# A change to a kernel

A Trainium2 kernel in raw Bass. Each change is traced through the code before it is run; then its result is given, and at the end why.

## The inputs

The reference program's inputs, by name, type and shape:

~~~text
L0_attn_x: float32 [1, 4096, 256]
L0_attn_ln_gamma: float32 [256]
L0_attn_ln_beta: float32 [256]
L0_attn_W_up: float32 [256, 256]
L0_attn_b_up: float32 [256]
L0_attn_conv_w: float32 [128, 1, 3]
L0_attn_conv_b: float32 [128]
L0_attn_W_delta: float32 [128, 128]
L0_attn_b_delta: float32 [128]
L0_attn_W_B: float32 [128, 64]
L0_attn_W_C: float32 [128, 64]
L0_attn_A_log: float32 [128, 64]
L0_attn_D: float32 [128]
L0_attn_W_down: float32 [128, 256]
L0_attn_b_down: float32 [256]
L0_ffn_gate: float32 [256, 8]
L0_ffn_experts_w1: float32 [8, 256, 1024]
L0_ffn_experts_w2: float32 [8, 1024, 256]
L0_ffn_experts_w3: float32 [8, 256, 1024]
~~~

## The kernel

This version passes the check below. Parts that the changes do not touch are left out, as marked.

~~~python
from contextlib import ExitStack
import numpy as np
import concourse.bass as bass
from concourse import mybir
P = 128
T, D, E, I, N = 4096, 256, 8, 1024, 64
NT = T // P
CH = 512
NC = T // CH
TC = CH // P
# ... lines 11 to 24 stand in the diff
TR = 4
H_RING, P_RING, B_RING, D_RING = 8, 8, 2, 4
EARLY_SETS, SETS = 3, 7
YH_RING = 6
EPS = 1e-5
F32, F32R, I32, U32 = mybir.dt.float32, mybir.dt.float32r, mybir.dt.int32, mybir.dt.uint32
# ... lines 31 to 54 stand in the diff
            for h in range(2):
# ... lines 56 to 63 stand in the diff
    by_pair[PAIR_COUNT] = [("down", NC - 1, 0), ("down", NC - 1, 1)]
# ... lines 65 to 71 stand in the diff
    work = [[] for _ in range(PAIR_COUNT)]
# ... lines 73 to 79 stand in the diff
                      dvec, w_dn, b_dn, gate, w_all, c_ident, c_upper, c_pick, c_win, c_first,
                      c_start, c_token, out):
    with ExitStack() as ctx:
        def sb(name, shape, dt=F32):
            return ctx.enter_context(nc.sbuf_tensor(name, shape, dt))
# ... lines 85 to 91 stand in the diff
        b_rep = sb("b_rep", [P, T])
        c_rep = sb("c_rep", [P, NC, CH + 2])
        spare = sb("spare", [P, 7, CH])
        wring = sb("wring", [P, KS, WROW])
        arena = sb("arena", [P, 24 * CH])
        stack = sb("stack", [P, 2, 2, CH], F32R)
        pick = sb("pick", [P, 2 * QUADS, P], F32R)
        sr = sb("sr", [P, 2, CH])
# ... lines 100 to 119 stand in the diff
        wbc = sb("wbc", [P, 2, P])
        wdn = sb("wdn", [P, D])
        vec = sb("vec", [P, 12])
        half = sb("half", [P, 5])
# ... lines 124 to 128 left out
        row_i = sb("row_i", [P, TILES], I32)
        new_i = sb("new_i", [P, TILES], I32)
# ... lines 131 to 133 left out
        ones, first, start, token = (hid[:, 3, a:b] for a, b in ((0, P), (P, P + E), (P + E, P + E + TILES),
                                                                 (P + E + TILES, P + E + TILES + NT)))
        gsb = hid[:, 3, 2 * P - 2 * E:2 * P].rearrange("p (h e) -> p h e", h=2)
        w_in = ue[:, :, 0:P]
# ... lines 138 to 144 stand in the diff
        stat = ring[:, 14, 0:6 * NT].rearrange("p (n k) -> p n k", k=6)
        mv = ring[:, 14, 192:192 + 2 * NT].rearrange("p (n k) -> p n k", k=2)
        rs, ve, root, ve2, root2 = (ring[:, 14, 256 + NT * k:256 + NT * (k + 1)] for k in range(5))
        def small(k, n=NT * E):
            return ring[:, 16 + k // 2, (k % 2) * 256:(k % 2) * 256 + n]
        def columns(b):
# ... lines 151 to 157 stand in the diff
            return range(EARLY + 2 * s, min(EARLY + 2 * s + 2, BATCHES))
        def stage(name):
            return spare[:, dict(thl=0, hi=0, thr=1, du=1, u=2, cv=3, ex=3, ln=4, lo=4, dlt=5, wm=6)[name], :]
        def of_chunk(rep, c, at):
            return rep[:, :, :].rearrange("p c t -> p (c t)")[:, c * (CH + 2) + at:c * (CH + 2) + at + CH]
# ... lines 163 to 180 left out
        banks = [ctx.enter_context(nc.psum_tensor(f"bank{i}", [P, 512], F32)) for i in range(8)]
        a_bank, du_bank, y_bank = banks[0:2], banks[2:4], banks[4]
        gu_bank, o_bank = banks[5:7], banks[7]
        def last_bank(c, h):
            return banks[2 * (c % 2) + h]
        def bank_of(turn):
            return gu_bank[NUMBER[turn] % 2]
        def product_bank(c, kind):
            return bank_of((kind, c, 0)) if c else banks[dict(conv=3, delta=0, b=1, c=2)[kind]]
        s_x = [sem(f"s_x{i}") for i in range(4)]
        s_first, s_cst, s_ones, s_mask, s_pick, s_xst = (sem(k) for k in ("s_first", "s_cst", "s_ones", "s_mask", "s_pick", "s_xst"))
        s_setup, s_aneg, s_norm1, s_yh, s_stat, s_root = (sem(k) for k in ("s_setup", "s_aneg", "s_norm1", "s_yh", "s_stat", "s_root"))
        s_xtr, s_xev, s_ytr, s_yev = (sem(k) for k in ("s_xtr", "s_xev", "s_ytr", "s_yev"))
# ... lines 194 to 200 stand in the diff
        s_dl = [sem(f"s_dl{i}") for i in range(D_RING)]
        s_sel, s_exp, s_bm, s_scan = (sem(k) for k in ("s_sel", "s_exp", "s_bm", "s_scan"))
        s_carry, s_hc, s_red, s_gated = (sem(k) for k in ("s_carry", "s_hc", "s_red", "s_gated"))
        s_dn, s_add, s_bias = (sem(k) for k in ("s_dn", "s_add", "s_bias"))
        s_w = [sem(f"s_w{i}") for i in range(KS)]
        s_xg, s_tr = sem("s_xg"), sem("s_tr")
        s_gu, s_xgT, s_th, s_gt, s_ue, s_hid = (sem(k) for k in ("s_gu", "s_xgT", "s_th", "s_gt", "s_ue", "s_hid"))
        s_o, s_oev = sem("s_o"), sem("s_oev")
        s_res = sem("s_res")
        s_ld = [sem(f"s_ld{k}") for k in range(NC)]
        s_again = sem("s_again")
        s_st = [sem(f"s_st{k}") for k in range(4)]
        s_f, s_tf, s_mix, s_fin = (sem(k) for k in ("s_f", "s_tf", "s_mix", "s_fin"))
        CONSTS = 19
        KD, KS_P = 5, 6
        STORES = 16 * 3
        def ge(eng, s, n):
            if n > 0:
                eng.wait_ge(s, n)
        block = ctx.enter_context(nc.Block())
        @block.sync
        def _(sp):
            sp.dma_start(ident[:, :], c_ident).then_inc(s_first, 16)
            sp.dma_start(gsb[:, :, :], gate.rearrange("(h p) e -> p h e", p=P)).then_inc(s_first, 16)
            sp.dma_start(token[:, :], c_token).then_inc(s_first, 16)
# ... lines 226 to 228 left out
            for dst, src in ((cpick, c_pick), (upper, c_upper), (win[:, :], c_win.rearrange("(c n) w -> n c w", c=2)),
# ... lines 230 to 236 left out
                sp.dma_start(dst, src).then_inc(s_cst, 16)
            for q in range(4):
                sp.wait_ge(s_norm1, 2 * q + 2)
                sp.dma_start(xn_d[1024 * q:1024 * q + 1024, :].rearrange("(n p) c -> p n c", p=P),
                             xn[:, 8 * q:8 * q + 8, :]).then_inc(s_xst, 16)
            def store_parts(c):
                sp.wait_ge(s_dlt, (c + 1) * KD)
                sp.dma_start(delta_d[:, cols(c)], stage("dlt")).then_inc(s_partd, 16)
                for n, name in enumerate(("hi", "lo")):
                    sp.dma_start(parts_d[n, :, cols(c)], stage(name)).then_inc(s_partd, 16)
            def load_stack(c):
                sp.wait_ge(s_partd, STORES * (c + 1))
                ge(sp, s_sel, PAIRS * (c - 1))
# ... lines 250 to 266 stand in the diff
                    sp.dma_start(result_rows(c, m),
                                 results[m * T + c * CH:m * T + (c + 1) * CH, :].rearrange("(n p) c -> p n c", p=P)
                                 ).then_inc(s_ld[c], 16)
            store_parts(0)
            load_stack(0)
            for s in range(PAIR_COUNT):
                c, at = s // PAIRS, s % PAIRS
                for name, cc, r in WORK[s]:
                    if name == "store":
                        store_parts(cc)
                    elif name == "stack":
                        load_stack(cc)
# ... lines 279 to 291 stand in the diff
                    sp.wait_ge(s_bm, (NC - 1) * PAIRS)
                    sp.wait_ge(s_hc, (NC - 1) * PAIRS)
                    sp.wait_ge(s_partd, STORES * NC)
                    sp.wait_ge(s_red, QUADS * (NC - 1) + 1)
                    for c in range(NC):
                        sp.dma_start(x_again[c], x[0, cols(c), :].rearrange("(n p) c -> p n c", p=P)).then_inc(s_again, 16)
            sp.wait_ge(s_gated, NC)
            sp.wait_ge(s_carry, NC * QUADS)
            for c in range(EARLY_SETS, SETS):
                load_results(c)
            for c in range(NC):
                sp.wait_ge(s_fin, 2 * c + 2)
                sp.dma_start(out[0, cols(c), :].rearrange("(n p) c -> p n c", p=P), out_rows(c)).then_inc(s_st[c % 4], 16)
                if c + SETS < NC:
                    load_results(c + SETS)
            for k in range(4):
                sp.wait_ge(s_st[k], 16 * NC // 4)
        @block.gpsimd
        def _(pool):
            pool.wait_ge(s_mask, 2)
            pool.wait_ge(s_cst, 16 * CONSTS)
            chosen = cpick.rearrange("p (a c) -> p a c", c=2).unsqueeze(2).broadcast_to([P, QUADS, N, 2])
            for part in range(2):
                ins = pool.tensor_scalar(pick[:, part * QUADS:(part + 1) * QUADS, :].rearrange("p a (n c) -> p a n c", c=2),
                                         chosen, mask[:, part:part + 1], None, ALU.mult)
# ... lines 317 to 333 stand in the diff
                    pool.wait_ge(s_bcev, 2 * c + 2)
                pool.wait_ge(s_scan, s + 1)
                ge(pool, s_red, (s - P_RING) // 4 + 1)
                pool.tensor_tensor(p_ring[:, s % P_RING, :], h_ring[:, s % H_RING, :], of_chunk(c_rep, c, 2),
                                   ALU.mult).then_inc(s_hc, 1)
            def bias_rows(c):
# ... lines 340 to 359 stand in the diff
                    if turn == "rows" and i + 1 < TILES:
                        gather_rows(i + 1)
                    elif turn == "step":
                        hidden(i, k)
            def silu_of_left(c):
                pool.wait_ge(s_sig, c + 1)
                if c:
                    pool.wait_ge(s_red, QUADS * (c - 1) + 1)
                pool.tensor_tensor(stage("u"), stage("thl"), stage("cv"), ALU.mult).then_inc(s_u, 1)
            def gate_of_right(c):
                pool.wait_ge(s_sig, c + 1)
                ge(pool, s_dn, 2 * (c - 1))
                pool.tensor_tensor(sr[:, c % 2, :], stage("thr"), b_rep[:, cols(c)], ALU.mult).then_inc(s_sr, 1)
            def delta_sum(c, part):
                base = KD * c
                if part == 0:
                    pool.wait_ge(s_sp, KS_P * c + 5)
                    pool.tensor_tensor(stage("dlt"), stage("dlt"), stage("ln"), ALU.add).then_inc(s_dlt, 1)
                elif part == 1:
                    pool.wait_ge(s_sp, KS_P * c + 6)
                    pool.tensor_tensor(stage("wm"), stage("wm"), stage("ex"), ALU.subtract).then_inc(s_dlt, 1)
                elif part == 2:
                    pool.wait_ge(s_dlt, base + 2)
                    pool.tensor_tensor(stage("dlt"), stage("dlt"), stage("wm"), ALU.subtract).then_inc(s_dlt, 1)
                else:
                    pool.wait_ge(s_dlt, base + 3)
                    pool.wait_ge(s_u, c + 1)
                    pool.tensor_tensor(stage("du"), stage("dlt"), stage("u"), ALU.mult).then_inc(s_dlt, 1)
            def low_part(c):
                pool.wait_ge(s_hi, c + 1)
                pool.tensor_tensor(stage("lo").bitcast(F32R), stage("du"), stage("hi"), ALU.subtract).then_inc(s_dlt, 1)
# ... lines 391 to 398 left out
            for s in range(PAIR_COUNT):
# ... lines 400 to 410 left out
                for name, c, r in WORK[s]:
# ... lines 412 to 416 left out
                        delta_sum(c, r)
                    elif name == "low":
                        low_part(c)
# ... lines 420 to 425 stand in the diff
        @block.scalar
        def _(act):
            for q in range(4):
# ... lines 429 to 457 left out
            def evict_halves(c):
                left, right = (banks[2], banks[3]) if c == 0 else (o_bank, gu_bank[0])
                act.wait_ge(s_lr, c + 1)
                act.activation(c_rep[:, c, 2:CH + 2], left[:, :], ACT.Identity, bias=vec[:, 4:5])
                if c < NC - 1:
                    act.activation(c_rep[:, c + 1, 0:2], left[:, CH - 2:CH], ACT.Identity, bias=vec[:, 4:5])
# ... lines 464 to 470 stand in the diff
                act.activation(stage("thl"), stage("cv"), ACT.Tanh)
                act.activation(stage("thr"), b_rep[:, cols(c)], ACT.Tanh).then_inc(s_tanh, 1)
            def sigmoids(c):
                act.wait_ge(s_tanh, c + 1)
                act.activation(stage("thl"), stage("thl"), ACT.Identity, bias=1.0)
                act.activation(stage("thr"), stage("thr"), ACT.Identity, bias=1.0).then_inc(s_sig, 1)
            def softplus(c, part):
                if part == 0:
                    act.wait_ge(s_dp, c + 1)
                    act.activation(stage("ex"), product_bank(c, "delta")[:, :], ACT.Abs, bias=vec[:, 10:11]).then_inc(s_sp, 1)
                    act.activation(stage("dlt"), product_bank(c, "delta")[:, :], ACT.Relu, bias=vec[:, 10:11]).then_inc(s_sp, 1)
                elif part == 1:
                    act.wait_ge(s_sp, KS_P * c + 1)
                    act.activation(stage("ex"), stage("ex"), ACT.Exp, scale=-1.0).then_inc(s_sp, 1)
                elif part == 2:
                    act.wait_ge(s_sp, KS_P * c + 3)
                    act.activation(stage("wm"), stage("ex"), ACT.Identity, bias=1.0).then_inc(s_sp, 1)
                    act.activation(stage("ln"), stage("ex"), ACT.Ln, bias=1.0).then_inc(s_sp, 1)
                else:
                    act.wait_ge(s_sp, KS_P * c + 4)
                    act.activation(stage("wm"), stage("wm"), ACT.Identity, bias=-1.0).then_inc(s_sp, 1)
            def high_part(c):
                act.wait_ge(s_dlt, KD * c + 4)
                act.activation(stage("hi").bitcast(F32R), stage("du"), ACT.Copy).then_inc(s_hi, 1)
            def evict_b(c):
                act.wait_ge(s_bc, 2 * c + 1)
                act.wait_ge(s_sr, c + 1)
                act.activation(b_rep[:, cols(c)], product_bank(c, "b")[:, :], ACT.Copy).then_inc(s_bcev, 1)
            def evict_c(c):
                act.wait_ge(s_bc, 2 * c + 2)
                act.activation(of_chunk(c_rep, c, 2), product_bank(c, "c")[:, :], ACT.Copy).then_inc(s_bcev, 1)
            def load_delta(s):
                c, ch = s // PAIRS, 32 * (s % 4) + 2 * ((s % PAIRS) // 4)
                if s % PAIRS == 0:
                    act.wait_ge(s_partd, STORES * (c + 1))
                ge(act, s_exp, s - D_RING + 1)
                act.dma_start(dl_ring[:, s % D_RING, :], delta_d[ch:ch + 2, cols(c)].unsqueeze(0).broadcast_to([N, 2, CH])
# ... lines 508 to 531 stand in the diff
                act.activation(carry[:, 4 * k:4 * k + 4], h_ring[:, r:r + 4, CH - 1], ACT.Copy).then_inc(s_carry, 1)
            def turns(here):
# ... lines 534 to 541 stand in the diff
                        evict_b(i)
                    elif turn == "c":
                        evict_c(i)
                    elif turn == "step":
# ... lines 546 to 552 stand in the diff
            evict_columns(0)
            evict_halves(0)
            scale_rows(2)
# ... lines 556 to 577 left out
            for s in range(PAIR_COUNT):
# ... lines 579 to 582 left out
                act.activation(a_bank[s % 2][:, :], dl_ring[:, s % D_RING, :], ACT.Exp,
                               scale=a_neg[:, s % PAIRS:s % PAIRS + 1]).then_inc(s_exp, 1)
# ... lines 585 to 596 left out
                        high_part(c)
                if s % 4 == 1 and s >= 5:
                    save_carry((s - 5) // 4)
# ... lines 600 to 605 stand in the diff
                act.wait_ge(s_f, c + 1)
                ge(act, s_fin, 2 * (c - 1))
                for h in range(2):
                    act.activation(last_bank(c, h)[:, :].rearrange("p (n c) -> p n c", c=D),
                                   half_rows(result_rows(c, 0), h), ACT.Tanh, scale=0.5).then_inc(s_tf, 1)
        @block.vector
        def _(v):
# ... lines 613 to 619 left out
            v.tensor_reduce(quarter[:, :], ident[:, :].rearrange("p (r k) -> p r k", k=32), AX.X, ALU.max).then_inc(s_mask, 1)
# ... lines 621 to 651 left out
            v.tensor_tensor(mask[:, :], quarter[:, 0:2], quarter[:, 2:4], ALU.add).then_inc(s_mask, 1)
# ... lines 653 to 657 left out
            v.tensor_scalar(half[:, 4:5], vec[:, 5:6], 0.5, None, ALU.mult).then_inc(s_setup, 1)
# ... lines 659 to 665 left out
            v.tensor_scalar(a_neg[:, :], a_neg[:, :], -1.0, None, ALU.mult).then_inc(s_setup, 1)
# ... lines 667 to 678 left out
            apart, ratio = small(3, NT), small(4, NT)
# ... lines 680 to 690 left out
            v.tensor_tensor(apart, m2, m1, ALU.subtract).then_inc(s_rex, 1)
            v.tensor_tensor(msk.rearrange("p (e n) -> p n e", n=NT), ne(hot1), ne(hot2), ALU.add).then_inc(s_cnt, 1)
# ... lines 693 to 696 left out
            v.wait_ge(s_cnt, 2)
            v.wait_ge(s_ones, 1)
            link(v.tensor_tensor_scan(out=incl, data0=small(11), data1=banks[7][:, 256:512], initial=0.0,
# ... lines 700 to 706 stand in the diff
            link(v.tensor_scalar(pad, need, float(SLOT), None, ALU.mult))
            link(v.tensor_tensor_scan(out=ends, data0=ones[:, 0:E], data1=pad, initial=0.0, op0=ALU.mult, op1=ALU.add))
            link(v.tensor_tensor(shift, ends, pad, ALU.subtract))
# ... lines 710 to 718 stand in the diff
            whole = ring[:, 17, 320:320 + 2 * NT].rearrange("p (k n) -> p k n", k=2).bitcast(U32)
            link(v.tensor_copy(whole, slot_hi))
            link(v.tensor_scalar(whole, whole, P - 1, None, ALU.bitwise_and))
# ... lines 722 to 728 left out
            for k in range(2):
                ins = v.tensor_scalar(goal[:, k, :], token[:, :], float(k * T + 1), None, ALU.add)
            ins.then_inc(s_slot, 1)
# ... lines 732 to 748 stand in the diff
                                       op0=ALU.add, op1=ALU.add).then_inc(s_placed, 1)
                v.wait_ge(s_placed, 3)
                v.tensor_copy(dest[:, :], place[:, :]).then_inc(s_placed, 1)
                v.wait_ge(s_placed, 4)
# ... lines 753 to 760 stand in the diff
            link(v.tensor_scalar(new, te2, float(E), None, ALU.is_lt))
            link(v.tensor_copy(live_i[:, :], new))
            link(v.tensor_scalar(te2, te2, float(E - 1), float(KS), ALU.min, ALU.mult))
# ... lines 764 to 766 left out
            v.tensor_copy(new_i[:, :], new).then_inc(s_table, 1)
            v.wait_ge(s_table, 1)
            def mult(s):
# ... lines 770 to 774 left out
                v.tensor_tensor(b_ring[:, s % B_RING, :], du_bank[s % 2][:, :], b_rep[:, cols(c)], ALU.mult).then_inc(s_bm, 1)
            def scan(s):
# ... lines 777 to 779 left out
                ge(v, s_hc, s - H_RING + 1)
                ge(v, s_carry, (s - H_RING) // 4 + 1)
                v.tensor_tensor_scan(out=h_ring[:, s % H_RING, :], data0=a_bank[s % 2][:, :],
# ... lines 783 to 800 stand in the diff
                rows = xn[:, c * TC + 2 * h:c * TC + 2 * h + 2, 0:D]
                v.tensor_tensor(rows, rows, bank_of(("down", c, h))[:, :].rearrange("p (n c) -> p n c", c=D), ALU.add
                                ).then_inc(s_add, 1)
            for s in range(PAIR_COUNT):
# ... lines 805 to 812 left out
                c, at = s // PAIRS, s % PAIRS
                if c and at == 5:
                    gate_chunk(c - 1)
                if s:
# ... lines 817 to 822 stand in the diff
            def mix(c):
                chain = [last_bank(c, h)[:, :].rearrange("p (n c) -> p n c", c=D) for h in range(2)]
                v.wait_ge(s_add, 2 * c + 2)
                ge(v, s_st[c % 4], 16 * (c // 4))
                for h in range(2):
                    v.wait_ge(s_tf, 2 * c + h + 1)
                    v.scalar_tensor_tensor(out=chain[h], in0=chain[h], scalar=1.0, in1=half_rows(result_rows(c, 0), h),
                                           op0=ALU.add, op1=ALU.mult).then_inc(s_mix, 1)
                for h in range(2):
                    v.wait_ge(s_mix, 4 * c + h + 1)
                    v.scalar_tensor_tensor(out=chain[h], in0=chain[h], scalar=0.5,
                                           in1=half_rows(xn[:, c * TC:(c + 1) * TC, :], h),
                                           op0=ALU.mult, op1=ALU.mult).then_inc(s_mix, 1)
                for h in range(2):
                    v.wait_ge(s_mix, 4 * c + h + 3)
                    v.tensor_tensor(half_rows(out_rows(c), h), chain[h], half_rows(x_again[c], h), ALU.add).then_inc(s_fin, 1)
# ... lines 839 to 845 left out
        def _(pe):
# ... lines 847 to 866 left out
            def transpose_y(c):
# ... lines 868 to 872 left out
                else:
                    pe.wait_ge(s_lrev, c)
# ... lines 875 to 885 left out
            def product(c, kind):
                if kind == "conv":
                    pe.wait_ge(s_lrev, c + 1)
# ... lines 889 to 891 left out
                    ins.then_inc(s_cv, 1)
                    return
                if kind == "delta":
                    pe.wait_ge(s_u, c + 1)
                w = wdl[:, :] if kind == "delta" else wbc[:, "bc".index(kind), :]
                pe.matmul(product_bank(c, kind)[:, :], w, stage("u"), start=True, stop=True).then_inc(s_dp if kind == "delta" else s_bc, 1)
# ... lines 898 to 906 left out
            pe.wait_ge(s_lrev, 1)
            for kind in ("conv", "delta", "b", "c"):
                product(0, kind)
            def place_batch(b):
# ... lines 911 to 917 stand in the diff
            for b in range(EARLY):
                place_batch(b)
            pe.wait_ge(s_pick, 1)
            pe.wait_ge(s_table, 1)
            live = {}
            def if_live(tile, products, bank, done):
# ... lines 924 to 930 left out
                with pe.Else():
                    pe.matmul(bank[:, 0:2], ident[:, :], ident[:, 0:2], start=True, stop=True).then_inc(done, 1)
            def reduce_quad(q):
# ... lines 934 to 937 left out
                if i == 0:
                    ge(pe, s_gated, q // QUADS)
                    pe.wait_ge(s_u, q // QUADS + 1)
                    pe.matmul(y_bank[:, :], taps[:, 3, :], stage("u"), start=True, stop=False, skip_group_check=True)
                for g in range(4):
                    ins = pe.matmul(y_bank[32 * g:32 * g + 32, :], win[:, 30 - 2 * i:62 - 2 * i],
                                    p_ring[:, (4 * q + g) % P_RING, :], start=False, stop=(i == QUADS - 1),
                                    skip_group_check=True)
                ins.then_inc(s_red, 1)
            def down(c, h):
                pe.wait_ge(s_gated, c + 1)
                for n in range(2):
                    ins = pe.matmul(bank_of(("down", c, h))[:, n * D:(n + 1) * D], sr[:, c % 2, (2 * h + n) * P:(2 * h + n + 1) * P],
# ... lines 951 to 987 stand in the diff
                c, g, i16 = s // PAIRS, s % 4, (s % PAIRS) // 4
                if s % PAIRS == 0:
                    pe.wait_ge(s_stack[c % 2], 32 * (c // 2 + 1))
# ... lines 991 to 994 left out
            def bank_free(n):
                if n < 2:
                    pe.wait_ge(s_lrev, NC)
# ... lines 998 to 1010 stand in the diff
                    pe.wait_ge(s_bcev, 2 * t + 1 + "bc".index(kind))
            def turns(here):
# ... lines 1013 to 1019 stand in the diff
                        transpose_rows(t)
                    elif kind == "step":
                        gate_and_up(t, k)
# ... lines 1023 to 1041 left out
def kernel(**inputs):
# ... lines 1043 to 1045 left out
    at, ff = "L0_attn_", "L0_ffn_"
# ... lines 1047 to 1051 left out
    arrays = dict(
# ... lines 1053 to 1058 left out
        w_all=np.concatenate([np.stack([w1, w3], 3).reshape(E * KS, P, 4 * P),
# ... lines 1060 to 1073 left out
~~~

## The check

Each version is built for the chip and then run in the instruction-level simulator with its race detector on. The run must end, and the outputs must be finite and agree with the reference within bounds. A version can fail by a data race, a semaphore race, a deadlock, NaN or inf, wrong values, a read of memory that it has not written, or a refusal by the build. The simulator fills memory that was never written with NaN and refuses most reads of bytes that still belong to an earlier tile. The race detector takes semaphore waits and drains, with what follows from them, as order. Queue order serves between TensorE's matmuls and transposes, except in the row-tile case below; on another engine it does not order a compute instruction's write after an earlier compute instruction's read, whatever the distance. It also counts as data races, when nothing orders them, two engines on one PSUM bank and 32-partition quadrant, reads included; two matmuls from different row tiles of one tiling mode into one bank and quadrant; and two Pool instructions in which different Q7 cores both read or both write the same 16 partitions, the cores being counted from each operand's start partition. A wait on an engine's compute instruction covers its earlier compute instructions. Most reads of SBUF or PSUM bytes last written under another tensor's name are refused, padding included.

## Change 1, to the kernel above

~~~diff
--- before.py
+++ after.py
@@ -11,14 +11,14 @@
 PAIRS = P // 2
 QUADS = PAIRS // 4
 PAIR_COUNT = NC * PAIRS
-SLOT = 256
-SH = SLOT // P
+SLOT = P
 FULL = 2 * T // SLOT
 TILES = FULL + E - 1
 KS = I // P
+STEPS = KS // 2
+SW = 2 * SLOT
 WROW = 2 * 2 * P + D
 BLOCKS = 2 * NT
-HALVES = TILES * SH
 BATCH = 4
 BATCHES = BLOCKS // BATCH
 EARLY = 8
@@ -31,24 +31,29 @@
 ALU, ACT, AX = mybir.AluOpType, mybir.ActivationFunctionType, mybir.AxisListType
 MOE_FIRST = 16
 PLACED_AT = 6
-TILE_PAIRS = 12
-WORK_AFTER = dict(tanh=("conv", 1), sigmoid=("conv", 2), silu=("conv", 3), right=("conv", 4), exp=("delta", 2), ln=("delta", 3),
+LONG_TILES = 67
+LONG, SHORT = 7, 5
+STEP_PAIR, OUT_PAIR, ROWS_PAIR = ((0, 2, 4, 5), (0, 1, 2, 3)), ((3, 6, 8, 8), (4, 4, 6, 6)), (6, 2)
+LOAD_OF = dict(step=4, out=2, rows=1, down=2, delta=2, b=2, c=2)
+WORK_AFTER = dict(conv=("pairs", 14), tanh=("pairs", 17), sigmoid=("pairs", 18), silu=("pairs", 19), right=("pairs", 20),
+                  exp=("delta", 2), ln=("delta", 3),
                   less=("delta", 4), sum=("delta", 5), round=("delta", 10), low=("delta", 11), store=("delta", 13),
                   stack=("delta", 17))
-WORK_PARTS = dict(sum=4)
+WORK_PARTS = dict(sum=4, conv=3)
 BIAS_AT = 61
 def turns_by_pair():
     by_pair = [[] for _ in range(PAIR_COUNT + 1)]
     by_pair[MOE_FIRST - 1].append(("rows", 0, 0))
     for i in range(TILES):
-        first = MOE_FIRST + TILE_PAIRS * i
-        for k in range(KS):
-            by_pair[first + 3 * (k // 2) + k % 2].append(("step", i, k))
-            by_pair[first + 3 * (k // 2) + 5].append(("out", i, k))
+        first = MOE_FIRST + LONG * min(i, LONG_TILES) + SHORT * max(i - LONG_TILES, 0)
+        form = int(i >= LONG_TILES)
         if i + 1 < TILES:
-            by_pair[first + 8].append(("rows", i + 1, 0))
+            by_pair[first + ROWS_PAIR[form]].append(("rows", i + 1, 0))
+        for j in range(STEPS):
+            by_pair[first + STEP_PAIR[form][j]].append(("step", i, j))
+            by_pair[first + OUT_PAIR[form][j]].append(("out", i, j))
     def next_free(s):
-        return next(p for p in range(s, PAIR_COUNT) if all(kind == "out" for kind, i, k in by_pair[p]))
+        return next(p for p in range(s, PAIR_COUNT) if sum(LOAD_OF[kind] for kind, i, j in by_pair[p]) <= 2)
     for c in range(NC):
         if c > 0:
             at = PAIRS * c + 6
@@ -56,8 +61,8 @@
                 at = next_free(at)
                 by_pair[at].append(("down", c - 1, h))
         if c + 1 < NC:
-            at = PAIRS * c + 14
-            for kind, apart in (("conv", 6), ("delta", 3), ("b", 3), ("c", 0)):
+            at = PAIRS * c + 21
+            for kind, apart in (("delta", 3), ("b", 3), ("c", 0)):
                 at = next_free(at)
                 by_pair[at].append((kind, c + 1, 0))
                 at += apart
@@ -65,7 +70,7 @@
     return by_pair
 BY_PAIR = turns_by_pair()
 PAIR_OF = {t: s for s, here in enumerate(BY_PAIR) for t in here}
-RESULTS_AT = min(PAIR_OF[("out", TILES - 1, KS - 1)] + 8, PAIR_COUNT - 1)
+RESULTS_AT = min(PAIR_OF[("out", TILES - 1, STEPS - 1)] + 8, PAIR_COUNT - 1)
 TURNS = [t for here in BY_PAIR for t in here if t[0] != "out"]
 NUMBER = {t: i for i, t in enumerate(TURNS)}
 def work_by_pair():
@@ -73,7 +78,8 @@
     for c in range(1, NC):
         for name, (kind, after) in WORK_AFTER.items():
             for r in range(WORK_PARTS.get(name, 1)):
-                work[PAIR_OF[(kind, c, 0)] + after + r].append((name, c, r))
+                first = PAIRS * (c - 1) if kind == "pairs" else PAIR_OF[(kind, c, 0)]
+                work[first + after + r].append((name, c, r))
     return work
 WORK = work_by_pair()
 def mamba_and_experts(nc, x, gam, bet, w_up, b_up, conv_w, conv_b, w_dl, b_dl, w_b2, w_c2, a_log,
@@ -85,7 +91,7 @@
         def sem(name):
             return ctx.enter_context(nc.semaphore(name))
         xn_d = nc.dram_tensor("xn_d", [T, D], F32).ap()
-        results = nc.dram_tensor("results", [2 * T + HALVES * P, D], F32).ap()
+        results = nc.dram_tensor("results", [2 * T + TILES * P, D], F32).ap()
         delta_d = nc.dram_tensor("delta_d", [P, T], F32).ap()
         parts_d = nc.dram_tensor("parts_d", [2, P, T], F32).ap()
         xn = sb("xn", [P, NT, D])
@@ -100,20 +106,20 @@
         taps = sb("taps", [P, 4, P])
         carry = sb("carry", [P, PAIRS])
         a_neg = sb("a_neg", [P, PAIRS])
-        xg = sb("xg", [P, SH, D])
-        dest = sb("dest", [P, HALVES], U32)
-        source = sb("source", [P, HALVES], U32)
-        weight = sb("weight", [P, HALVES])
-        place = sb("place", [P, HALVES])
+        xg = sb("xg", [P, 2, D])
+        dest = sb("dest", [P, TILES], U32)
+        source = sb("source", [P, TILES], U32)
+        weight = sb("weight", [P, TILES])
+        place = sb("place", [P, TILES])
         iota = sb("iota", [P, P])
-        halves = sb("halves", [P, HALVES])
+        tiles = sb("tiles", [P, TILES])
         beyond = sb("beyond", [P, 1])
-        xgT = sb("xgT", [P, 2, 2, SLOT])
-        o_sb = sb("o_sb", [P, SH, D])
-        th = sb("th", [P, SLOT])
-        gt = sb("gt", [P, 2, SLOT])
-        ue = sb("ue", [P, 2, SLOT])
-        hid = sb("hid", [P, 4, SLOT])
+        xgT = sb("xgT", [P, 4, 2, SLOT])
+        o_sb = sb("o_sb", [P, 2, D])
+        th = sb("th", [P, SW])
+        gt = sb("gt", [P, 2, SW])
+        ue = sb("ue", [P, 2, SW])
+        hid = sb("hid", [P, 4, SW])
         ident = sb("ident", [P, P])
         win = sb("win", [P, 62])
         wdl = sb("wdl", [P, P])
@@ -138,7 +144,7 @@
         yh = wring[:, :, :].rearrange("p k c -> p (k c)").rearrange("p (n c) -> p n c", c=D)
         prob, slot_hi, slot_lo, goal = (route[:, 2 * k:2 * k + 2, :] for k in range(4))
         ring = arena[:, :].rearrange("p (r t) -> p r t", t=CH)
-        colsT = (xgT[:, :, :, :].rearrange("p a h t -> p a (h t)"), ring[:, 22:24, :])
+        colsT = (xgT[:, :, :, :].rearrange("p (x a) h t -> p x (a h t)", x=2), ring[:, 22:24, :])
         h_ring, p_ring = ring[:, 0:H_RING, :], ring[:, H_RING:H_RING + P_RING, :]
         b_ring = ring[:, H_RING + P_RING:H_RING + P_RING + B_RING, :]
         dl_ring = ring[:, H_RING + P_RING + B_RING:H_RING + P_RING + B_RING + D_RING, :]
@@ -151,7 +157,7 @@
             return (xg, o_sb)[b % 2][:, :, :].rearrange("p s c -> p (s c)").rearrange("p (n c) -> p n c", c=P)
         def hots(b):
             home = b_rep[:, T - 2 * CH * (1 + b % 2):T - 2 * CH * (b % 2)]
-            return home[:, 0:BATCH * 2 * HALVES].rearrange("p (n a h) -> p n a h", n=BATCH, a=2)
+            return home[:, 0:BATCH * 2 * TILES].rearrange("p (n a h) -> p n a h", n=BATCH, a=2)
         def blocks(rep, b):
             return rep[:, b // (NT // BATCH), (b * BATCH) % NT:(b * BATCH) % NT + BATCH]
         def batches_at(s):
@@ -194,7 +200,7 @@
         s_lr, s_lrev, s_logit = (sem(k) for k in ("s_lr", "s_lrev", "s_logit"))
         s_rt, s_rex, s_rex2, s_cnt, s_slot, s_table = (sem(k) for k in ("s_rt", "s_rex", "s_rex2", "s_cnt", "s_slot", "s_table"))
         s_val, s_hot, s_perm, s_placed = (sem(k) for k in ("s_val", "s_hot", "s_perm", "s_placed"))
-        s_cv, s_cvs, s_tanh, s_sig, s_u, s_sr = (sem(k) for k in ("s_cv", "s_cvs", "s_tanh", "s_sig", "s_u", "s_sr"))
+        s_cv, s_cvs, s_taps, s_tanh, s_sig, s_u, s_sr = (sem(k) for k in ("s_cv", "s_cvs", "s_taps", "s_tanh", "s_sig", "s_u", "s_sr"))
         s_dp, s_bc, s_bcev, s_sp, s_dlt, s_hi = (sem(k) for k in ("s_dp", "s_bc", "s_bcev", "s_sp", "s_dlt", "s_hi"))
         s_partd = sem("s_partd")
         s_stack = [sem("s_stack0"), sem("s_stack1")]
@@ -250,17 +256,20 @@
                 for n in range(2):
                     sp.dma_start(stack[64 * n:64 * n + 64, c % 2, :, :].bitcast(F32),
                                  parts_d[n, :, cols(c)].rearrange("(j c) t -> c j t", c=64)).then_inc(s_stack[c % 2], 16)
-            def load_weights(i):
-                row = sp.value_load(row_i[0:1, i:i + 1], min_val=0, max_val=(E - 1) * KS)
-                new = sp.value_load(new_i[0:1, i:i + 1], min_val=0, max_val=1)
-                with sp.If(new > 0):
-                    for k in range(KS):
-                        ge(sp, s_o, KS * (i - 1) + k + 1)
-                        sp.dma_start(wring[:, k, :], w_all[bass.ds(row + k, 1), :, :].rearrange("a p c -> p (a c)")
+            rows_at, is_new = {}, {}
+            def load_weights(i, steps):
+                if i not in rows_at:
+                    rows_at[i] = sp.value_load(row_i[0:1, i:i + 1], min_val=0, max_val=(E - 1) * KS)
+                    is_new[i] = sp.value_load(new_i[0:1, i:i + 1], min_val=0, max_val=1)
+                slots = [2 * j + r for j in steps for r in range(2)]
+                with sp.If(is_new[i] > 0):
+                    for k in slots:
+                        ge(sp, s_o, STEPS * (i - 1) + k // 2 + 1)
+                        sp.dma_start(wring[:, k, :], w_all[bass.ds(rows_at[i] + k, 1), :, :].rearrange("a p c -> p (a c)")
                                      ).then_inc(s_w[k], 16)
                 with sp.Else():
-                    for k in range(KS):
-                        ge(sp, s_o, KS * (i - 1) + k + 1)
+                    for k in slots:
+                        ge(sp, s_o, STEPS * (i - 1) + k // 2 + 1)
                         sp.sem_inc(s_w[k], 16)
             def load_results(c):
                 for m in range(2):
@@ -279,13 +288,13 @@
                 if s == MOE_FIRST - 3:
                     sp.wait_ge(s_ytr, NC)
                     sp.wait_ge(s_table, 1)
-                    load_weights(0)
-                for turn, i, k in BY_PAIR[s]:
-                    if turn == "step" and k == 0 and i:
-                        load_weights(i)
+                    load_weights(0, range(STEPS))
+                for turn, i, j in BY_PAIR[s]:
+                    if turn == "out" and i + 1 < TILES:
+                        load_weights(i + 1, [j])
                 if s == RESULTS_AT:
-                    sp.wait_ge(s_o, KS * TILES)
-                    sp.wait_ge(s_res, 16 * SH * TILES)
+                    sp.wait_ge(s_o, STEPS * TILES)
+                    sp.wait_ge(s_res, 16 * TILES)
                     for c in range(EARLY_SETS):
                         load_results(c)
                 if s == (NC - 1) * PAIRS + 12:
@@ -317,17 +326,15 @@
             ins.then_inc(s_pick, 1)
             def values_of_halves(b):
                 pool.wait_ge(s_hot, 2 * b + 1)
-                shape = [P, BATCH, HALVES]
+                shape = [P, BATCH, TILES]
                 goals, weights = hots(b)[:, :, 0, :], hots(b)[:, :, 1, :]
                 pool.tensor_tensor(goals, weights, blocks(goal, b).unsqueeze(2).broadcast_to(shape), ALU.mult).then_inc(s_val, 1)
                 pool.wait_ge(s_val, 2 * b + 1)
                 pool.tensor_tensor(weights, weights, blocks(prob, b).unsqueeze(2).broadcast_to(shape), ALU.mult).then_inc(s_val, 1)
             def gather_rows(i):
                 ge(pool, s_tr, i)
-                for s in range(SH):
-                    n = SH * i + s
-                    pool.indirect_dma_start(xg[:, s, :], None, xn_d,
-                                            bass.IndirectOffsetOnAxis(source[:, n:n + 1], 0)).then_inc(s_xg, 16)
+                pool.indirect_dma_start(xg[:, i % 2, :], None, xn_d,
+                                        bass.IndirectOffsetOnAxis(source[:, i:i + 1], 0)).then_inc(s_xg, 16)
             def state_by_c(s):
                 c = s // PAIRS
                 if s % PAIRS == 0:
@@ -340,20 +347,19 @@
                 pool.wait_ge(s_xst, 16 * 4)
                 rows = xn[:, c * TC:(c + 1) * TC, 0:D]
                 pool.tensor_tensor(rows, rows, bdn[:, :].unsqueeze(1).broadcast_to([P, TC, D]), ALU.add).then_inc(s_bias, 1)
-            def hidden(i, kk):
-                k = KS * i + kk
+            def hidden(i, j):
+                k = STEPS * i + j
                 pool.wait_ge(s_gt, k + 1)
                 pool.wait_ge(s_ue, k + 1)
                 ge(pool, s_o, k - 3)
                 pool.tensor_tensor(hid[:, k % 4, :], gt[:, k % 2, :], ue[:, k % 2, :], ALU.mult).then_inc(s_hid, 1)
             def scatter_results(i):
                 pool.wait_ge(s_oev, i + 1)
-                for s in range(SH):
-                    pool.indirect_dma_start(results, bass.IndirectOffsetOnAxis(dest[:, SH * i + s:SH * i + s + 1], 0),
-                                            o_sb[:, s, :], None).then_inc(s_res, 16)
+                pool.indirect_dma_start(results, bass.IndirectOffsetOnAxis(dest[:, i:i + 1], 0),
+                                        o_sb[:, i % 2, :], None).then_inc(s_res, 16)
             def after_outs(here):
                 for turn, i, k in here:
-                    if turn == "out" and k == KS - 1:
+                    if turn == "out" and k == STEPS - 1:
                         scatter_results(i)
             def after_turns(here):
                 for turn, i, k in here:
@@ -420,6 +426,8 @@
                 if s % PAIRS == BIAS_AT:
                     bias_rows(s // PAIRS)
             state_by_c(PAIR_COUNT - 1)
+            for here in BY_PAIR[PAIR_COUNT - 2:PAIR_COUNT]:
+                after_outs(here)
             for c in range(NC):
                 pool.wait_ge(s_ld[c], 32)
                 pool.tensor_tensor(result_rows(c, 0), result_rows(c, 0), result_rows(c, 1), ALU.add).then_inc(s_f, 1)
@@ -464,7 +472,6 @@
                 act.activation(b_rep[:, cols(c)], right[:, :], ACT.Identity, bias=half[:, 4:5], scale=0.5).then_inc(s_lrev, 1)
             def evict_conv(c):
                 act.wait_ge(s_cv, c + 1)
-                ge(act, s_partd, STORES * c)
                 act.activation(stage("cv"), product_bank(c, "conv")[:, :], ACT.Identity, bias=half[:, 3:4]).then_inc(s_cvs, 1)
             def tanhs(c):
                 act.wait_ge(s_cvs, c + 1)
@@ -508,24 +515,21 @@
                               ).then_inc(s_dl[s % D_RING], 16)
             def evict_rows(i):
                 act.wait_ge(s_tr, i + 1)
-                act.activation(xgT[:, i % 2, :, :].rearrange("p h t -> p (h t)"), bank_of(("rows", i, 0))[:, :], ACT.Copy
+                act.activation(xgT[:, i % 2, :, :].rearrange("p h t -> p (h t)"), bank_of(("rows", i, 0))[:, 0:SW], ACT.Copy
                                ).then_inc(s_xgT, 1)
-            def tanh_and_up(i, kk):
-                k, bank = KS * i + kk, bank_of(("step", i, kk))
+            def tanh_and_up(i, j):
+                k, bank = STEPS * i + j, bank_of(("step", i, j))
                 act.wait_ge(s_gu, k + 1)
                 ge(act, s_gt, k)
-                act.activation(th[:, :], bank[:, 0:SLOT], ACT.Tanh, scale=0.5).then_inc(s_th, 1)
+                act.activation(th[:, :], bank[:, 0:SW], ACT.Tanh, scale=0.5).then_inc(s_th, 1)
                 ge(act, s_hid, k - 1)
-                act.activation(ue[:, k % 2, :], bank[:, SLOT:2 * SLOT], ACT.Copy).then_inc(s_ue, 1)
+                act.activation(ue[:, k % 2, :], bank[:, SW:2 * SW], ACT.Copy).then_inc(s_ue, 1)
             def evict_out(i):
-                act.wait_ge(s_o, KS * (i + 1))
+                act.wait_ge(s_o, STEPS * (i + 1))
                 if i == 0:
                     act.wait_ge(s_placed, 5)
-                ge(act, s_res, 16 * SH * i)
-                for s in range(SH):
-                    ins = act.activation(o_sb[:, s, :], o_bank[:, s * D:(s + 1) * D], ACT.Identity,
-                                         scale=weight[:, SH * i + s:SH * i + s + 1])
-                ins.then_inc(s_oev, 1)
+                ge(act, s_res, 16 * i)
+                act.activation(o_sb[:, i % 2, :], o_bank[:, 0:D], ACT.Identity, scale=weight[:, i:i + 1]).then_inc(s_oev, 1)
             def save_carry(q):
                 act.wait_ge(s_scan, 4 * q + 4)
                 r, k = (4 * q) % H_RING, q % QUADS
@@ -534,8 +538,6 @@
                 for turn, i, k in here:
                     if turn == "rows":
                         evict_rows(i)
-                    elif turn == "conv":
-                        evict_conv(i)
                     elif turn == "delta":
                         softplus(i, 0)
                     elif turn == "b":
@@ -546,7 +548,7 @@
                         tanh_and_up(i, k)
             def outs(here):
                 for turn, i, k in here:
-                    if turn == "out" and k == KS - 1:
+                    if turn == "out" and k == STEPS - 1:
                         evict_out(i)
             scale_rows(0)
             scale_rows(1)
@@ -600,6 +602,7 @@
                 if s:
                     outs(BY_PAIR[s - 1])
                 turns(BY_PAIR[s])
+            outs(BY_PAIR[PAIR_COUNT - 1])
             save_carry(PAIR_COUNT // 4 - 1)
             act.wait_ge(s_scan, PAIR_COUNT)
             for c in range(NC):
@@ -700,7 +703,7 @@
                                       op0=ALU.mult, op1=ALU.add))
             link(v.tensor_tensor(excl, incl, banks[7][:, 256:512], ALU.subtract))
             link(v.tensor_tensor(cnt, iv[:, :, NT - 1], xv[:, :, 0], ALU.subtract))
-            te = ring[:, 16, 0:E * TILES].rearrange("p (e t) -> p e t", t=TILES)
+            te = ring[:, 12:14, :].rearrange("p a t -> p (a t)")[:, 0:E * TILES].rearrange("p (e t) -> p e t", t=TILES)
             link(v.tensor_tensor(te, start[:, :].unsqueeze(1).broadcast_to([P, E, TILES]),
                                  cnt.unsqueeze(2).broadcast_to([P, E, TILES]), ALU.is_lt))
             link(v.tensor_reduce(need, te, AX.X, ALU.add))
@@ -710,9 +713,7 @@
             link(v.tensor_tensor(shift, shift, xv[:, :, 0], ALU.subtract))
             link(v.tensor_tensor(slotf, excl, banks[7][:, 0:256], ALU.add))
             link(v.tensor_tensor(sv, sv, shift.unsqueeze(2).broadcast_to([P, E, NT]), ALU.add))
-            for half_tile in range(SH):
-                v.tensor_scalar(halves[:, :].rearrange("p (t h) -> p t h", h=SH)[:, :, half_tile], start[:, :],
-                                float(P * half_tile), None, ALU.add)
+            v.tensor_copy(tiles[:, :], start[:, :])
             for k, hot in enumerate((hot1, hot2)):
                 link(v.tensor_tensor(ne(tmp), ne(hot), slotf.rearrange("p (e n) -> p n e", n=NT), ALU.mult))
                 link(v.tensor_reduce(slot_hi[:, k, :], ne(tmp), AX.X, ALU.add))
@@ -732,17 +733,17 @@
             def one_hots(b):
                 v.wait_ge(s_slot, 1)
                 ge(v, s_perm, b - 1)
-                v.tensor_tensor(hots(b)[:, :, 1, :], blocks(slot_hi, b).unsqueeze(2).broadcast_to([P, BATCH, HALVES]),
-                                halves[:, :].unsqueeze(1).broadcast_to([P, BATCH, HALVES]), ALU.is_equal).then_inc(s_hot, 1)
+                v.tensor_tensor(hots(b)[:, :, 1, :], blocks(slot_hi, b).unsqueeze(2).broadcast_to([P, BATCH, TILES]),
+                                tiles[:, :].unsqueeze(1).broadcast_to([P, BATCH, TILES]), ALU.is_equal).then_inc(s_hot, 1)
                 v.tensor_tensor(columns(b), blocks(slot_lo, b).unsqueeze(2).broadcast_to([P, BATCH, P]),
                                 iota[:, :].unsqueeze(1).broadcast_to([P, BATCH, P]), ALU.is_equal).then_inc(s_hot, 1)
             def placed():
-                goals, weights = y_bank[:, 0:HALVES], y_bank[:, HALVES:2 * HALVES]
+                goals, weights = y_bank[:, 0:TILES], y_bank[:, TILES:2 * TILES]
                 v.wait_ge(s_perm, BATCHES)
                 v.tensor_scalar(place[:, :], goals, 0.5, None, ALU.is_lt).then_inc(s_placed, 1)
                 v.tensor_copy(weight[:, :], weights)
                 v.wait_ge(s_placed, 1)
-                v.scalar_tensor_tensor(out=place[:, :], in0=halves[:, :], scalar=beyond[:, :], in1=place[:, :],
+                v.scalar_tensor_tensor(out=place[:, :], in0=tiles[:, :], scalar=beyond[:, :], in1=place[:, :],
                                        op0=ALU.add, op1=ALU.mult).then_inc(s_placed, 1)
                 v.wait_ge(s_placed, 2)
                 v.scalar_tensor_tensor(out=place[:, :], in0=goals, scalar=-1.0, in1=place[:, :],
@@ -753,8 +754,8 @@
                 v.tensor_scalar(source[:, :], dest[:, :], T - 1, None, ALU.bitwise_and).then_inc(s_placed, 1)
             for b in range(EARLY):
                 one_hots(b)
-            tl = ring[:, 16, 0:TILES * E].rearrange("p (t e) -> p t e", e=E)
-            te2, new = ring[:, 16, 400:400 + TILES], ring[:, 16, 450:450 + TILES]
+            tl = ring[:, 12:14, :].rearrange("p a t -> p (a t)")[:, 0:TILES * E].rearrange("p (t e) -> p t e", e=E)
+            te2, new = ring[:, 15, 0:TILES], ring[:, 15, P:P + TILES]
             link(v.tensor_tensor(tl, start[:, :].unsqueeze(2).broadcast_to([P, TILES, E]),
                                  ends.unsqueeze(1).broadcast_to([P, TILES, E]), ALU.is_ge))
             link(v.tensor_reduce(te2, tl, AX.X, ALU.add))
@@ -783,18 +784,28 @@
                                      data1=b_ring[:, s % B_RING, :], initial=carry[:, q:q + 1],
                                      op0=ALU.mult, op1=ALU.add).then_inc(s_scan, 1)
             def gates(here):
-                for turn, i, kk in here:
+                for turn, i, j in here:
                     if turn == "step":
-                        k = KS * i + kk
+                        k = STEPS * i + j
                         v.wait_ge(s_th, k + 1)
                         v.wait_ge(s_ue, k + 1)
                         ge(v, s_hid, k - 1)
                         v.scalar_tensor_tensor(out=gt[:, k % 2, :], in0=th[:, :], scalar=1.0,
-                                               in1=bank_of((turn, i, kk))[:, 0:SLOT], op0=ALU.add, op1=ALU.mult).then_inc(s_gt, 1)
+                                               in1=bank_of((turn, i, j))[:, 0:SW], op0=ALU.add, op1=ALU.mult).then_inc(s_gt, 1)
             def gate_chunk(c):
                 v.wait_ge(s_red, QUADS * (c + 1))
                 v.wait_ge(s_sr, c + 1)
                 v.tensor_tensor(sr[:, c % 2, :], y_bank[:, :], sr[:, c % 2, :], ALU.mult).then_inc(s_gated, 1)
+            def conv(c, tap):
+                cv = stage("cv")
+                if tap == 0:
+                    v.wait_ge(s_partd, STORES * c)
+                    v.wait_ge(s_lrev, c + 1)
+                    v.tensor_scalar(cv, of_chunk(c_rep, c, 2), half[:, 2:3], half[:, 3:4], ALU.mult, ALU.add).then_inc(s_taps, 1)
+                else:
+                    v.wait_ge(s_taps, 2 * (c - 1) + tap)
+                    v.scalar_tensor_tensor(out=cv, in0=of_chunk(c_rep, c, 2 - tap), scalar=half[:, 2 - tap:3 - tap],
+                                           in1=cv, op0=ALU.mult, op1=ALU.add).then_inc(s_taps if tap == 1 else s_cvs, 1)
             def add_rows(c, h):
                 v.wait_ge(s_dn, 2 * c + h + 1)
                 v.wait_ge(s_bias, c + 1)
@@ -817,6 +828,9 @@
                     for turn, t, h in BY_PAIR[s - 1]:
                         if turn == "down":
                             add_rows(t, h)
+                for name, t, r in WORK[s]:
+                    if name == "conv":
+                        conv(t, r)
             scan(PAIR_COUNT - 1)
             gates(BY_PAIR[PAIR_COUNT - 1])
             gate_chunk(NC - 1)
@@ -911,7 +925,7 @@
                 pe.wait_ge(s_hot, 2 * b + 2)
                 pe.wait_ge(s_val, 2 * b + 2)
                 for n in range(BATCH):
-                    ins = pe.matmul(y_bank[:, 0:2 * HALVES], columns(b)[:, n, :],
+                    ins = pe.matmul(y_bank[:, 0:2 * TILES], columns(b)[:, n, :],
                                     hots(b)[:, n, :, :].rearrange("p a h -> p (a h)"),
                                     start=(b == 0 and n == 0), stop=(b == BATCHES - 1 and n == BATCH - 1))
                 ins.then_inc(s_perm, 1)
@@ -951,37 +965,37 @@
                                     wdn[:, :], start=True, stop=True)
                 ins.then_inc(s_dn, 1)
             def expert_out(k):
-                i, r = k // KS, k % KS
+                i, r = k // STEPS, k % STEPS
                 pe.wait_ge(s_hid, k + 1)
                 if r == 0:
                     ge(pe, s_oev, i)
                 def products():
-                    for s in range(SH):
-                        ins = pe.matmul(o_bank[:, s * D:(s + 1) * D], hid[:, k % 4, s * P:(s + 1) * P],
-                                        wring[:, r, 4 * P:WROW], start=(r == 0 and s == 0), stop=(r == KS - 1),
-                                        skip_group_check=True)
+                    for m in range(2):
+                        ins = pe.matmul(o_bank[:, 0:D], hid[:, k % 4, m * SLOT:(m + 1) * SLOT], wring[:, 2 * r + m, 4 * P:WROW],
+                                        start=(r == 0 and m == 0), stop=(r == STEPS - 1 and m == 1), skip_group_check=True)
                     return ins
                 if_live(i, products, o_bank, s_o)
             def transpose_rows(i):
                 bank = bank_of(("rows", i, 0))
-                pe.wait_ge(s_xg, 32 * (i + 1))
+                pe.wait_ge(s_xg, 16 * (i + 1))
                 def products():
                     for h in range(2):
-                        for s in range(SH):
-                            ins = pe.transpose(bank[:, h * SLOT + s * P:h * SLOT + (s + 1) * P],
-                                               xg[:, s, h * P:(h + 1) * P], ident[:, :])
+                        ins = pe.transpose(bank[:, h * SLOT:(h + 1) * SLOT], xg[:, i % 2, h * P:(h + 1) * P], ident[:, :])
                     return ins
                 if_live(i, products, bank, s_tr)
-            def gate_and_up(i, kk):
-                bank = bank_of(("step", i, kk))
-                if kk == 0:
+            def gate_and_up(i, j):
+                bank = bank_of(("step", i, j))
+                if j == 0:
                     pe.wait_ge(s_xgT, i + 1)
-                pe.wait_ge(s_w[kk], 16 * (i + 1))
+                for k in (2 * j, 2 * j + 1):
+                    pe.wait_ge(s_w[k], 16 * (i + 1))
                 def products():
-                    for m in range(2):
-                        for h in range(2):
-                            ins = pe.matmul(bank[:, m * SLOT:(m + 1) * SLOT], wring[:, kk, (2 * m + h) * P:(2 * m + h + 1) * P],
-                                            xgT[:, i % 2, h, :], start=(h == 0), stop=(h == 1))
+                    for r in range(2):
+                        for m in range(2):
+                            for h in range(2):
+                                ins = pe.matmul(bank[:, m * SW + r * SLOT:m * SW + (r + 1) * SLOT],
+                                                wring[:, 2 * j + r, (2 * m + h) * P:(2 * m + h + 1) * P],
+                                                xgT[:, i % 2, h, :], start=(h == 0), stop=(h == 1))
                     return ins
                 if_live(i, products, bank, s_gu)
             def spread(s):
@@ -998,13 +1012,11 @@
                     return
                 kind, t, k = TURNS[n - 2]
                 if kind == "step":
-                    pe.wait_ge(s_gt, KS * t + k + 1)
+                    pe.wait_ge(s_gt, STEPS * t + k + 1)
                 elif kind == "rows":
                     pe.wait_ge(s_xgT, t + 1)
                 elif kind == "down":
                     pe.wait_ge(s_add, 2 * t + k + 1)
-                elif kind == "conv":
-                    pe.wait_ge(s_cvs, t + 1)
                 elif kind == "delta":
                     pe.wait_ge(s_sp, KS_P * t + 2)
                 else:
@@ -1013,7 +1025,7 @@
                 for turn in here:
                     kind, t, k = turn
                     if kind == "out":
-                        expert_out(KS * t + k)
+                        expert_out(STEPS * t + k)
                         continue
                     bank_free(NUMBER[turn])
                     if kind == "rows":
~~~

### Trace

1. Hunks in order.
- Constants: `SLOT` 256→128, `FULL` 64, `TILES` 71, `STEPS` 4, `SW` 256.
- Schedule: tile lengths 7 then 5, `LOAD_OF`, the conv turn dropped, conv work at pairs 14 to 16 of the chunk before.
- `results` rows; `xg`, `o_sb`, `xgT`, `th/gt/ue/hid`, `tiles`, `place/dest/source/weight` shapes; `colsT` and `hots` views; new `s_taps`.
- SP: `load_weights(i, steps)` into `wring`, `s_w`, waits on `s_o`.
- Pool: one gather and one scatter per tile, an `after_outs` tail.
- ACT: `evict_conv` loses its `s_partd` wait and its turn; eviction widths; an `outs` tail.
- DVE: `te`/`tl` to ring rows 12:14, `te2`/`new` to row 15, `conv(c, tap)` using `s_taps`, `s_cvs`.
- PE: `expert_out`, `transpose_rows`, `gate_and_up`, `bank_free`.

2. Sizes. The hid[:,3] constants end at 128+8+71+32 = 239, and `gsb` starts at 256-16 = 240, so they are disjoint. `hots` needs 4*2*71 = 568 of 1024. `y_bank` uses 142 columns. `te` uses 568 of the 1024 floats in two rows. `te2` is 0:71 and `new` is 128:199. Most SBUF tensors keep their size or shrink: `xgT` stays at 1024 floats and `hid` at 4*256. `columns(b)` views 512 floats of `xg` or `o_sb`, as needed for 4 blocks of 128.

3. Tile count: the sum of ceil(n_e/128) is at most 64+7 = 71. Empty slots go to at most about 8192+8960+127 = 17279, inside 8192+71*128 = 17280 rows. The fill of `beyond` and `c_start` is on left-out lines.

4. Do `te`, `tl`, `new` in rows 12, 13, 15 meet anyone? `p_ring` is rows 8 to 15, first written in `state_by_c` after `wait_ge(s_scan, s + 1)`, which is later on DVE than the tables. `stat` and `rs` are in row 14, which is skipped. `columns` uses `xg` and `o_sb`, not the ring. Earlier arena users on hidden lines cannot be seen; no printed line conflicts.

5. Schedule, long form: steps at 0,2,4,5, outs at 3,6,8,8, rows at 6. Loads per pair mod 7: pair 1 has 4, pair 3 has 2, pair 6 has 3. `next_free` therefore lands on pair 3 of a tile, once per 7. Delta for c+1 is at most 64c+27, b +7, c +14; `stack` at delta+17 still falls inside the chunk. The downs of chunk 6 start from 454, before 485, where the short form (no free pair) begins. Tile 70 starts at 500, its last outs are at 506, and `RESULTS_AT` is min(514, 511) = 511. All indices exist.

6. Weights. `load_weights(i+1,[j])` waits `s_o >= STEPS*i + j + 1`, that is out(i,j), the last reader of slots 2j and 2j+1; the steps reading them precede it on PE. PE waits `s_w[k] >= 16*(i+1)`. The next increment follows out(i,j), which follows that PE wait, so no wait is met by the wrong increment. First trip: -4+0+1 < 0, no wait. Transition: tile 66 outs at 481,484,486,486; tile 67 steps at 485 to 488; j=2 is loaded at 486 and used at 487. Within pair 486, tile 66's outs were appended before tile 67's step. No cycle there.

7. `hid[:, k%4]` waits `s_o >= k-3`, out(k-4). Short form: step 2 of the next tile at +7 needs the out at +6. It closes. `xgT[:, i%2]` is overwritten after `s_tr i+1`, on PE later than all steps of tile i-2. `xg[:, i%2]` is written after `s_tr >= i`, `o_sb` after `s_res >= 16*i`.

8. PSUM groups. `gate_and_up` fills m*256+r*128 region by region, each with its start and stop before the next. The Trainium skill's PSUM page says `first_mm` clears bits, not data, so finished regions stay. `expert_out` starts only at r=0, m=0 and stops at r=3, m=1; products use `hid[:, k%4, m*SLOT:...]` against slot 2r+m, matching the r order in `gate_and_up`. A dead tile writes 2 columns and old finite data is evicted, the rows going beyond.

9. Can `bank_free` lock in the short form? Turns fall at pairs 0,1,2(rows),2(step),3. The step at 2 waits `s_gt` of the step at pair 1. The tail `scan(PAIR_COUNT - 1)`, `gates(BY_PAIR[PAIR_COUNT-1])` suggests gates lag one pair, so DVE serves it in its pair 2. That DVE turn needs `mult(2)` and thus PE's spread(2). Whether spread(s) precedes `turns(BY_PAIR[s])` on PE is on a left-out line. With spread first, all else needed lies in ACT pair 1 and before. ACT's step at 3 needs hidden(step 1), from DVE pair 2 and Pool pair 2 or 3; neither needs ACT pair 3. No printed cycle.

10. SP at pair 460 waits `s_red >= 113`. Loads come at least three pairs before use while this region is long form, and Pool at pair 460 itself needs reduce 114. No printed cycle. At 511 SP waits `s_res` 16*71: the scatter of tile 70 follows ACT's eviction at 507.

11. DVE conv. Tap 0 waits `s_partd >= 48c` and `s_lrev >= c+1`; tap 1 waits `s_taps` 2(c-1)+1, tap 2 waits 2(c-1)+2. Slot 3 is shared by `cv` and `ex`: readers of chunk c-1's `ex` precede `s_dlt`, and so `s_partd`. ACT's `thl`/`thr` writes over `hi` and `du` lost their own wait; they follow `s_cvs`, which follows DVE's `s_partd` wait. That closes it.

12. `s_cvs` is now incremented by ACT for c=0 and DVE after. Could DVE's increment meet `tanhs(0)`'s wait? conv(1,0) waits `s_partd` 48, which needs chunk 0's `s_dlt`, `s_u`, `s_sig`, `s_tanh`, hence that wait has passed. Ordered.

13. Does conv read the left half before it is overwritten? `evict_c(c)` waits `s_bc 2c+2`, behind `s_u`, `s_sig`, `s_tanh`, `s_cvs`. Columns 0:2 of chunk c come from `evict_halves(c-1)`, covered by `s_lrev`. Offsets 2,1,0 pair with half columns 2,1,0, a causal order; the filling of `half[:, 0:3]` is hidden, but its width 5 was already there. Operands are fp32 SBUF with [P,1] scalars of one dtype, legal on VectorE by the Trainium skill's Vector page. `u` is overwritten after `s_red 16(c-1)+1`, behind the old readers.

14. Weighing: no fault is met in the printed lines. The riskiest new access is DVE's conv writing `stage("cv")` with ACT's dependent writes, closed by `v.wait_ge(s_partd, STORES * c)`. The residual risk is the tighter short-form schedule, a possible deadlock on hidden loop order, then the reuse of ring rows 12 to 15. The forecast is a pass.

Verdict before the run: it passes the check (chance of passing: 75 in 100).

### Result

The version passed the check. It also gave the right result on a Trainium2 chip.

## Why change 1 passed

A near version failed with a semaphore race:

~~~text
SemaphoreRace: Activation (I-16410) waits for semaphore $182 s_res >= 1072, which can be met by Pool (I-11436) (incremented it to 1072) and also by Pool (I-11475) (incremented it to 1088): on hardware the wait may pass after either.
~~~

From that version to this one:

~~~diff
--- before.py
+++ after.py
@@ -529,5 +529,5 @@
                 if i == 0:
                     act.wait_ge(s_placed, 5)
-                ge(act, s_res, 16 * (i - 1))
+                ge(act, s_res, 16 * i)
                 act.activation(o_sb[:, i % 2, :], o_bank[:, 0:D], ACT.Identity, scale=weight[:, i:i + 1]).then_inc(s_oev, 1)
             def save_carry(q):
~~~

The easiest place to break is the output buffer. `o_sb[:, i % 2, :]` now has two slots, so tile i reuses the slot of tile i-2, and a looser wait looks sufficient. All scatters share `s_res`, and `evict_out(i)` runs `ge(act, s_res, 16 * i)`: every scatter before tile i must have landed. `scatter_results(i)` itself waits `s_oev, i + 1`, which this eviction supplies. So only one scatter can be in flight.

The near version waited `16 * (i - 1)`. Its message gives 1072 = 16*67, so i = 68. That eviction reuses slot 0 and needs scatter 66, which brings the count to 1072. Scatter 67, reaching 1088, could already be in flight from slot 1. These are very likely I-11436 and I-11475.

The rule is in the Trainium skill's DMA page: a DMA's 16 counts come from engines that finish independently, so two DMAs in flight on one semaphore can fill each other's count. The wait could then pass while scatter 66 still reads slot 0. With `16 * i`, the value is 1088 and no later scatter has been issued. The near version on a chip: not run.

The trace in hindsight. The forecast was right. Step 7 decided the buffer, with "`o_sb` after `s_res >= 16*i`", but gave only the wait; it did not say that this wait leaves only one scatter in flight. Step 14 named conv as riskiest, while the near run points at `s_res`. Steps 3, 4, 9, 10 and 13 leaned on left-out lines: the fill of `beyond`, earlier arena users, PE and Pool loop order, and `half`. Step 10's 114 fits `state_by_c(460)`; the tail `state_by_c(PAIR_COUNT - 1)` suggests a lag of one pair, giving 113. The pass settles the doubts about a deadlock in the short form and about ring rows 12 to 15 for the simulator, and the chip run gave the right result.

To carry over. When a buffer filled or drained by DMA gains a second slot but keeps one semaphore, check whether a wait for an older DMA can be met while a newer one is in flight; unless earlier waits or drains, with what follows from them, already order the waiter after the increments that meet the wait, the wait must count every DMA on that semaphore whose increment is ordered neither after the wait nor after the increments it counts.
